# A change to a kernel

A Trainium2 kernel in raw Bass. Each change is traced through the code before it is run; then its result is given, and at the end why.

## The inputs

From the reference program:

~~~python
kernel_name = 'mk_adaln_d1_jaxref_r8_3e5533'
~~~

The reference program's inputs, by name, type and shape:

~~~text
L0_attn_x: float32 [2, 1024, 128]
L0_attn_Wq: float32 [256, 128]
L0_attn_Wk: float32 [256, 128]
L0_attn_Wv: float32 [1024, 128]
L0_attn_Wk_enc: float32 [256, 128]
L0_attn_Wv_enc: float32 [1024, 128]
L0_attn_Wout: float32 [128, 1024]
L0_ffn_W1: float32 [8, 128, 512]
L0_ffn_b1: float32 [8, 512]
L0_ffn_W2: float32 [8, 512, 128]
L0_ffn_b2: float32 [8, 128]
L0_ffn_Wr: float32 [128, 8]
L0_ffn_br: float32 [8]
L0_c: float32 [2, 128]
L0_wmod: float32 [128, 768]
~~~

## The kernel

This version passes the check below. Parts that the changes do not touch are left out, as marked.

~~~python
from contextlib import ExitStack
import concourse.bass as bass
from concourse import mybir
F32 = mybir.dt.float32
F16 = mybir.dt.float16
BF16 = mybir.dt.bfloat16
ACT = mybir.ActivationFunctionType
ALU = mybir.AluOpType
AX = mybir.AxisListType
P = 128
B, N, D = 2, 1024, 128
H, FD, HD = 16, 16, 64
ENC = 64
E, PF = 8, 512
PT = PF // P
TILES = B * N // P
BT = N // P
PAIRS = H // 2
NP = B * PAIRS
CH = 4
CT = TILES // CH
VW = 130
VROW = (2 * BT + 1) * VW
EPS = 1e-12
LN_EPS = 1e-5
SQ_SCALE = 0.25 * 2.0 ** -0.5
SQ_BIAS = 2.0 ** -0.5
A_BUFS = 4
S_BUFS = 2
LAG = 3
def _units():
    first = lambda s: [(0, 512, s, 0, 0), (512, 384, s, 1, 128), (896, 128, s, 3, 384)]
    full = lambda s, j: [(0, 512, s, j, 512), (512, 512, s, j + 1, 512)]
    last = lambda s: [(0, 512, s, 4, 512), (512, 384, s, 5, 640), (896, 128, s, 7, 896)]
    mid = [(0, 256, 0, 2, 256), (256, 256, 0, 6, 768), (512, 256, 1, 2, 256), (768, 256, 1, 6, 768)]
    enc = [(0, 512, None, "enc", 0), (512, 512, None, "enc", 512)]
    return [enc, first(0), first(1), mid, full(0, 0), full(0, 2), last(0), full(1, 0), full(1, 2), last(1)]
UNITS = _units()
NU = len(UNITS)
MASKED = (1, 2, 3, 6, 9)
DONE_AFTER = {3: [(0, 0), (1, 0)], 6: [(0, 1)], 9: [(1, 1)]}
GROUPS = [(0, 0), (1, 0), (0, 1), (1, 1)]
def adaln_block(nc, x, wqkT, wvT, woT, w1, b1T, w2, b2, wr, br, cT, wmod, ident, half_count, before, out):
    ctx = ExitStack()
    with ctx:
        def sb(name, shape, dt):
            return ctx.enter_context(nc.sbuf_tensor(name, shape, dt))
        def sem(name):
            return ctx.enter_context(nc.semaphore(name))
        xs = sb("xs", [P, TILES, D], F32)
        hTf = sb("hTf", [P, TILES * P], F32)
        hh = sb("hh", [P, TILES * P], F16)
        hl = sb("hl", [P, TILES * P], F16)
        ch = sb("ch", [P, TILES * P], F16)
        cl = sb("cl", [P, TILES * P], F16)
        WA = 3 * 256 + 3 * 1024
        wah = sb("wah", [P, WA], F16)
        wal = sb("wal", [P, WA], F16)
        Q0, K0, KE0, V0, VE0, O0 = 0, 256, 512, 768, 768 + 1024, 768 + 2048
# ... lines 60 to 63 left out
        C = sb("C", [P, NP, BT, 2, HD + 1], F32)
# ... lines 65 to 67 left out
        def view(byte, shape, dt):
            n = 1
            for s in shape:
                n *= s
            size = n * (4 if dt == F32 else 2)
            a = arena[:, byte // 4:(byte + size) // 4]
            if dt != F32:
                a = a.bitcast(dt)
            if len(shape) > 1:
                names = "abcd"[:len(shape)]
                a = a.rearrange(f"p ({' '.join(names)}) -> p {' '.join(names)}",
                                **{n_: s for n_, s in zip(names, shape)})
            return a
# ... lines 81 to 85 left out
        plain = {n_: view(8192 * i, [B, 2, N], F16) for i, n_ in enumerate(("qh", "ql", "kh", "kl"))}
        A32 = [view(4096 * i, [1024], F32) for i in range(A_BUFS)]
        Alo = [view(16384 + 2048 * i, [1024], F16) for i in range(A_BUFS)]
        SLOT = 9088
        qS = [view(24576 + SLOT * i, [N], F16) for i in range(2)]
        kS = [view(24576 + SLOT * i + 2048, [N + P], F16) for i in range(2)]
        vS = [view(24576 + SLOT * i + 4352, [VROW], F16) for i in range(2)]
# ... lines 93 to 97 left out
        G = [view(8192 * i, [PT, 512], F32) for i in range(2)]
        Glo = [view(16384 + 4096 * i, [PT, 512], F16) for i in range(2)]
        acc = view(32768, [TILES, D], F32)
        kenc_sb = hTf[:, 0:N].bitcast(F16).rearrange("p (b c s g t) -> p b c s g t", b=B, c=2, s=2, g=2)
        kenc = [[[kenc_sb[:, b, part, s] for s in range(2)] for part in range(2)] for b in range(B)]
        vencst = sb("vencst", [P, B, PAIRS, VW], F16)
        stats = view(30720 + 1024, [TILES, 6], F32)
# ... lines 105 to 114 left out
        zr = sb("zr", [P, 2, H], F32)
        wrs = sb("wrs", [P, E], F32)
        brs = sb("brs", [P, E], F32)
        bef = view(45568, [E, E], F32)
        b1s = sb("b1s", [P, E, PT], F32)
        b2s = view(45056, [D], F32)
# ... lines 121 to 126 left out
        ps = ctx.enter_context(nc.psum_tensor("ps", [P, 8, 512], F32))
        Sb = [ps[:, 2 * i:2 * i + 2, :].rearrange("p a b -> p (a b)") for i in range(2)]
        sQ = nc.dram_tensor("scratch_q", [B, P, PAIRS, N], F16, kind="Internal").ap()
        sK = nc.dram_tensor("scratch_k", [B, P, PAIRS, N], F16, kind="Internal").ap()
        sKE = nc.dram_tensor("scratch_k_enc", [B, P, PAIRS, P], F16, kind="Internal").ap()
        sV = nc.dram_tensor("scratch_v", [NP, P, VROW], F16, kind="Internal").ap()
        ld_c = sem("c_loaded"); ld_x = sem("x_loaded"); ld_wa = sem("attn_weights_loaded")
# ... lines 134 to 138 left out
        setup_done = sem("setup_done"); kenc_zero = sem("kenc_zeroed"); pool_turn = sem("pool_turn")
        st_done = sem("bn_stats_done"); agg_done = sem("bn_aggr_done")
# ... lines 141 to 147 left out
        enc_ps = sem("enc_products"); enc_hi = sem("enc_hi"); enc_lo = sem("enc_lo")
        slot = [sem("slot0_loaded"), sem("slot1_loaded")]
# ... lines 150 to 152 left out
        y_free = sem("y_bank_free")
        z_done = sem("z_done"); an_done = sem("normalized"); at_ps = sem("attn_transposed")
        at_hi = sem("attnT_hi"); at_lo = sem("attnT_lo"); o_ps = sem("out_products"); g_done = sem("gated")
        x1_done = sem("x1_done")
# ... lines 157 to 161 left out
        prj_c = sem("running_sums_out"); count_done = sem("half_counts_in_C"); chain = sem("vector_chain"); z0 = sem("den_ready"); dn_free = sem("down_bank_free")
        TOTAL_PRJ = 5 * 4
        def part_at(name, c, g):
            return plain[name][:, bass.ds(c // 2, 1), g, bass.ds((c % 2) * 512, 512)].rearrange("p a t -> p (a t)")
        def sums_at(c, i, half):
            at = C[:, bass.ds((c // 2) * PAIRS + 4 * half, 4), bass.ds((c % 2) * CT + i, 1), :, 0:HD]
            return at.rearrange("p n a s e -> p (n a) s e")
        block = ctx.enter_context(nc.Block())
        @block.sync
        def _(sp):
            sp.dma_start(cs[:], cT).then_inc(ld_c, 16)
            sp.dma_start(wms, wmod).then_inc(ld_c, 16)
            for q in range(4):
                sp.dma_start(xs[:, CT * q:CT * q + CT, :],
                             x[CT * q:CT * q + CT].rearrange("t p d -> p t d")).then_inc(ld_x, 16)
            sp.dma_start(id32[:], ident).then_inc(ld_k, 16)
            sp.dma_start(wst[:, 0:V0], wqkT).then_inc(ld_wa, 16)
            sp.dma_start(wst[:, V0:O0], wvT).then_inc(ld_wa, 16)
            sp.dma_start(wst[:, O0:WA], woT).then_inc(ld_wa, 16)
            sp.dma_start(ffs, w1).then_inc(ld_w1, 16)
            for dst, src in ((hc[:], half_count), (wrs[:], wr), (b1s[:], b1T)):
# ... lines 183 to 186 left out
            def store_v(c):
                for i in range(CT):
                    sp.wait_ge(prj_out, 12 * c + 4 + 2 * (i + 1))
                    b, t = c // 2, CT * (c % 2) + i
                    sp.dma_start(sV[PAIRS * b:PAIRS * (b + 1), :, 2 * VW * t:2 * VW * (t + 1)].rearrange("n p v -> p n v"),
                                 vst[:, i % 2]).then_inc(v_stored[i % 2], 16)
            def store_stack(b):
                for name, dst, rows in (("qh", sQ, (0, 2)), ("ql", sQ, (1, 3)), ("kh", sK, (0, 1)), ("kl", sK, (2, 3))):
                    for s in range(2):
                        for r in rows:
                            to = dst[b, 64 * s + 16 * r:64 * s + 16 * r + 16].rearrange("i (k g) t -> k i (g t)", g=2)
                            sp.dma_start(to, plain[name][64 * s:64 * s + 64, b].rearrange("p g t -> p (g t)"))\
                              .then_inc(stacked[b], 16)
            def store_encoder(b):
                sp.wait_ge(enc_lo, 2 * b + 1)
                for part, rows in ((0, (0, 1)), (1, (2, 3))):
                    for s in range(2):
                        for r in rows:
                            to = sKE[b, 64 * s + 16 * r:64 * s + 16 * r + 16].rearrange("i (k g) t -> k i (g t)", g=2)
                            sp.dma_start(to, kenc[b][part][s][64 * s:64 * s + 64].rearrange("p g t -> p (g t)"))\
                              .then_inc(stacked[b], 16)
                sp.wait_ge(enc_lo, 2 * b + 2)
                sp.dma_start(sV[PAIRS * b:PAIRS * (b + 1), :, 2 * VW * BT:VROW].rearrange("n p v -> p n v"), vencst[:, b]).then_inc(stacked[b], 16)
            sp.sem_inc(v_stored[0], 16)
            sp.sem_inc(v_stored[1], 16)
            for c in range(CH):
                store_v(c)
                if c % 2:
                    store_stack(c // 2)
            store_encoder(0)
            store_encoder(1)
            def load(n, hf):
                for dst, src in ((qS[hf], sQ), (kS[hf][:, 0:N], sK), (kS[hf][:, N:N + P], sKE)):
                    at = src[bass.ds(n // PAIRS, 1), :, bass.ds(n % PAIRS, 1), :]
                    sp.dma_start(dst, at.rearrange("a p n t -> (a p) (n t)")).then_inc(slot[hf], 16)
                sp.dma_start(vS[hf], sV[bass.ds(n, 1)].rearrange("a p t -> (a p) t")).then_inc(slot[hf], 16)
            STACK = 16 * (16 + 8 + 1)
            for hf in range(2):
                sp.wait_ge(v_stored[hf], 16 * (TILES // 2 + 1))
            for b in range(B):
                sp.wait_ge(stacked[b], STACK)
            sp.wait_ge(ff_split, 4)
            load(0, 0)
            load(1, 1)
            sp.dma_start(bef, before).then_inc(ld_b2, 16)
            for q in range(4):
                sp.dma_start(b2s[32 * q:32 * q + E, :], b2).then_inc(ld_b2, 16)
# ... lines 234 to 242 left out
        def _(gp):
# ... lines 244 to 249 left out
            for n, (ready, hi, lo) in enumerate(((ld_w1, w1h[:].rearrange("p e f -> p (e f)"), w1l[:].rearrange("p e f -> p (e f)")),
                                                 (ld_w2, w2h[:].rearrange("p e a d -> p (e a d)"), w2l[:].rearrange("p e a d -> p (e a d)")))):
                gp.wait_ge(ready, 16)
                gp.tensor_scalar(hi, ffs, 1.0, 0.0, ALU.mult, ALU.add).then_inc(ff_split, 1)
                gp.wait_ge(ff_split, 2 * n + 1)
                gp.tensor_tensor(lo, ffs, hi, ALU.subtract).then_inc(ff_split, 1)
            gp.wait_ge(clo_done, B)
            gp.memset(hTf[:, 0:N], 0.0).then_inc(kenc_zero, 1)
            def tri(ap, blocks):
                return nc.gpsimd.affine_select(out=ap, in_=ap, compare_op=ALU.is_ge, fill=0.0, base=0,
                                               pattern=[[0, blocks], [1, P]], channel_multiplier=-1)
            def squared(it, k):
                gp.wait_ge(sq_done, it * (2 * NU) + (k + 1))
                gp.sem_inc(pool_turn, 1)
            with gp.Fori(0, NP // 2) as it:
# ... lines 265 to 277 left out
            gp.sem_inc(an_done, 2)
            with gp.Fori(0, BT) as t:
                for b in range(B):
                    gp.wait_ge(z_done, t * 2 + (b + 1))
                    src = C[:, PAIRS * b:PAIRS * (b + 1), bass.ds(t, 1), :, 0:HD].rearrange("p n a s e -> p (n a) s e")
                    zz = zr[:, b, :].rearrange("p (n s) -> p n s", s=2)[:, :, :, None].to_broadcast([P, PAIRS, 2, HD])
                    gp.wait_ge(at_ps, t * 2 + (b + 1))
                    gp.sem_inc(pool_turn, 1)
                    gp.tensor_tensor(an[b].rearrange("p (n s) e -> p n s e", s=2), src, zz, ALU.mult).then_inc(an_done, 1)
        @block.scalar
        def _(act):
            act.wait_ge(ld_c, 32)
            nc.scalar.activation(scT[:], cs[:], ACT.Silu).then_inc(silu_done, 1)
            def stddev(k):
                act.wait_ge(var_done, k)
                nc.scalar.activation(rs[:, 1, :], rs[:, 0, :], ACT.Sqrt).then_inc(std_done, 1)
            def hidden_hi(k):
                with act.Fori(0, CH) as c:
                    act.wait_ge(hTf_done, CH * k + c + 1)
                    nc.scalar.activation(hh[:, bass.ds(c * 512, 512)], hTf[:, bass.ds(c * 512, 512)], ACT.Copy).then_inc(hh_done, 1)
# ... lines 298 to 301 left out
            for b in range(B):
                act.wait_ge(scan_done, b + 1)
                nc.scalar.activation(ch[:, N * b:N * b + N], cums, ACT.Copy, scale=0.5).then_inc(chi_done, 1)
            act.wait_ge(setup_done, 1)
            act.wait_ge(clo_done, B)
            act.wait_ge(count_done, 1)
            act.sem_inc(prj_c, 8)
            with act.Fori(0, CH) as c:
                for u in range(TOTAL_PRJ):
# ... lines 311 to 321 left out
                    else:
                        i, half = (u - 12) // 2, u % 2
                        nc.scalar.activation(sums_at(c, i, half), bank.rearrange("p (a s e) -> p a s e", a=4, s=2),
                                             ACT.Copy).then_inc(prj_c, 1)
            act.wait_ge(kenc_zero, 1)
            for b in range(B):
                act.wait_ge(enc_ps, 2 * b + 1)
                for s in range(2):
                    nc.scalar.activation(kenc_sb[:, b, 0, s, :, 64 * s:64 * s + 64],
                                         ps[:, 4, 0:128].rearrange("p (g t) -> p g t", g=2), ACT.Copy).then_inc(enc_hi, 1)
                act.wait_ge(enc_ps, 2 * b + 2)
                for s in range(2):
                    nc.scalar.activation(vencst[64 * s:64 * s + 64, b, :, 0:HD],
                                         ps[64 * s:64 * s + 64, 5, :].rearrange("p (a e) -> p a e", e=HD), ACT.Copy).then_inc(enc_hi, 1)
            nc.scalar.preload_act_table(ACT.Square)
            with act.Fori(0, NP // 2) as it:
                for k in range(2 * NU):
                    act.wait_ge(s_ready, it * (2 * NU) + (k + 1))
                    act.wait_ge(av_done, it * (2 * NU) + (k + 1))
                    nc.scalar.activation(A32[k % A_BUFS], Sb[k % S_BUFS], ACT.Square, bias=sqb[:, 0:1],
# ... lines 342 to 362 left out
        def _(v):
            step = [0]
            def link(ins):
                step[0] += 1
                ins.then_inc(chain, 1)
                v.wait_ge(chain, step[0])
            v.wait_ge(silu_done, 1)
            nc.vector.tensor_copy(scb, scT[:, :, None].to_broadcast([P, B, P])).then_inc(scb_done, 1)
            def statistics(k):
                if k == 0:
                    v.wait_ge(ld_x, 16 * CH)
                for t in range(TILES):
                    nc.vector.bn_stats(stats[:, t, :], xs[:, t, :]).then_inc(st_done, 1)
                for t in range(TILES):
                    v.wait_ge(st_done, TILES * k + t + 1)
                    nc.vector.bn_aggr(mv[:, t, :], stats[:, t, :]).then_inc(agg_done, 1)
                v.wait_ge(agg_done, TILES * (k + 1))
                nc.vector.tensor_scalar(rs[:, 0, :], mv[:, :, 1], LN_EPS, None, ALU.add).then_inc(var_done, 1)
                v.wait_ge(var_done, k + 1)
                v.wait_ge(std_done, k + 1)
                link(nc.vector.reciprocal(rs[:, 2, :], rs[:, 1, :]))
                link(nc.vector.tensor_tensor(rs[:, 3, :], rs[:, 2, :], rs[:, 2, :], ALU.mult))
                link(nc.vector.tensor_tensor(rs[:, 3, :], rs[:, 3, :], rs[:, 0, :], ALU.mult))
                link(nc.vector.tensor_scalar(rs[:, 3, :], rs[:, 3, :], -0.5, 1.5, ALU.mult, ALU.add))
                link(nc.vector.tensor_tensor(rs[:, 2, :], rs[:, 2, :], rs[:, 3, :], ALU.mult))
            def normalise(k, dst):
                for t in range(TILES):
                    last = nc.vector.tensor_scalar(dst[:, t, :], xs[:, t, :], mv[:, t, 0:1], rs[:, 2, t:t + 1],
                                                   ALU.subtract, ALU.mult)
                    if t % CT == CT - 1:
                        last.then_inc(xn_done, 1)
            def modulate(k):
                for c in range(CH):
                    v.wait_ge(tr_done, CH * k + c + 1)
                    b = c // 2
                    nc.vector.tensor_scalar(hTf[:, 512 * c:512 * c + 512], ps[:, 4 + c % 2, :],
                                            modT[:, 2 * k + 1, b:b + 1], modT[:, 2 * k, b:b + 1],
                                            ALU.mult, ALU.add).then_inc(hTf_done, 1)
            def hidden_lo(k):
                with v.Fori(0, CH) as c:
                    v.wait_ge(hh_done, CH * k + c + 1)
                    nc.vector.tensor_tensor(hl[:, bass.ds(c * 512, 512)], hTf[:, bass.ds(c * 512, 512)],
                                            hh[:, bass.ds(c * 512, 512)], ALU.subtract).then_inc(hl_done, 1)
# ... lines 406 to 423 left out
            for b in range(B):
# ... lines 425 to 427 left out
                nc.vector.tensor_tensor_scan(cums, hTf[:, N * b:N * b + N], hTf[:, N * b:N * b + N], 0.0,
                                             ALU.add, ALU.bypass).then_inc(scan_done, 1)
                v.wait_ge(chi_done, b + 1)
                nc.vector.scalar_tensor_tensor(out=cl[:, N * b:N * b + N], in0=cums, scalar=0.5,
                                               in1=ch[:, N * b:N * b + N], op0=ALU.mult, op1=ALU.subtract).then_inc(clo_done, 1)
            v.wait_ge(ld_k, 16 * 5)
            for n in range(NP):
                last = nc.vector.tensor_copy(C[:, n, :, :, HD], hc[:, :, None].to_broadcast([P, BT, 2]))
            last.then_inc(count_done, 1)
            v.wait_ge(setup_done, 1)
            with v.Fori(0, CH) as c:
                for u in range(12):
# ... lines 440 to 445 left out
                    elif u < 12:
# ... lines 447 to 449 left out
                        nc.vector.tensor_tensor(pair[:, :, :, HD + 1:2 * HD + 1], bank.rearrange("p (a s e) -> p a s e", a=4, s=2),
                                                pair[:, :, :, 0:HD], ALU.subtract).then_inc(prj_out, 1)
            for b in range(B):
                v.wait_ge(enc_hi, 4 * b + 2)
                for s in range(2):
                    last = nc.vector.tensor_tensor(kenc_sb[:, b, 1, s, :, 64 * s:64 * s + 64],
                                                   ps[:, 4, 0:128].rearrange("p (g t) -> p g t", g=2),
                                                   kenc_sb[:, b, 0, s, :, 64 * s:64 * s + 64], ALU.subtract)
                last.then_inc(enc_lo, 1)
                v.wait_ge(enc_hi, 4 * b + 4)
                for s in range(2):
                    last = nc.vector.tensor_tensor(vencst[64 * s:64 * s + 64, b, :, HD + 1:2 * HD + 1],
                                                   ps[64 * s:64 * s + 64, 5, :].rearrange("p (a e) -> p a e", e=HD),
                                                   vencst[64 * s:64 * s + 64, b, :, 0:HD], ALU.subtract)
                last.then_inc(enc_lo, 1)
            def low(it, k):
                if k % NU in MASKED or k % NU == 0:
                    n = sum(1 for j in range(k + 1) if j % NU in MASKED or j % NU == 0)
                    v.wait_ge(mk_done, it * (2 * (len(MASKED) + 1)) + n)
                else:
                    v.wait_ge(sq_done, it * (2 * NU) + (k + 1))
                a = A32[k % A_BUFS]
                hi = a.bitcast(BF16).rearrange("p (n two) -> p n two", two=2)[:, :, 1]
                nc.vector.tensor_tensor(Alo[k % A_BUFS], a, hi, ALU.subtract).then_inc(lo_done, 1)
            def evacuate(it, k):
                hf = k // NU
                v.wait_ge(av_done, it * (2 * NU) + (k + 1 + A_BUFS))
                for s, half in DONE_AFTER[k % NU]:
                    acc_c = C[:, bass.ds(it * 2 + hf, 1), 4 * half:4 * half + 4, s, :].rearrange("p a t e -> p (a t) e")
                    y = ps[:, 4 + 2 * s + half, 0:4 * (HD + 1)].rearrange("p (t e) -> p t e", t=4)
                    nc.vector.tensor_tensor(acc_c, y, acc_c, ALU.add).then_inc(y_free, 1)
# ... lines 481 to 489 left out
            with v.Fori(0, BT) as t:
                for b in range(B):
                    den = C[:, PAIRS * b:PAIRS * (b + 1), bass.ds(t, 1), :, HD].rearrange("p n a s -> p (n a) s")
                    if b == 0:
                        v.wait_ge(y_free, 4 * NP + 4)
                    v.wait_ge(an_done, t * 2 + (b + 1))
                    nc.vector.tensor_scalar(zr[:, b, :].rearrange("p (n s) -> p n s", s=2), den, EPS, None, ALU.add).then_inc(z0, 1)
                    v.wait_ge(z0, t * 2 + (b + 1))
                    nc.vector.reciprocal(zr[:, b, :], zr[:, b, :]).then_inc(z_done, 1)
                for b in range(B):
                    v.wait_ge(at_hi, t * 2 + (b + 1))
                    nc.vector.tensor_tensor(aTl[b].rearrange("p a t -> p (a t)"), Sb[b], aTh[b].rearrange("p a t -> p (a t)"),
                                            ALU.subtract).then_inc(at_lo, 1)
                for b in range(B):
                    xt = xs[:, bass.ds(t + BT * b, 1), :].rearrange("p a d -> p (a d)")
                    v.wait_ge(o_ps, t * 2 + (b + 1) + 2)
                    nc.vector.tensor_tensor(tmp[b], ps[:, 4 + b, 0:D], gate[:, b, :], ALU.mult).then_inc(g_done, 1)
                    v.wait_ge(g_done, t * 2 + (b + 1) + 2)
                    nc.vector.tensor_tensor(xt, xt, tmp[b], ALU.add).then_inc(x1_done, 1)
            v.wait_ge(x1_done, TILES)
            statistics(1)
# ... lines 511 to 547 left out
                def accumulate(e):
                    v.wait_ge(dn_ps, c * E + (e + 1) + 2)
                    v.wait_ge(dn_free, c * E + (e + 2))
                    for i in range(CT):
                        at = acc[:, bass.ds(c * CT + i, 1), :].rearrange("p a d -> p (a d)")
                        last = nc.vector.scalar_tensor_tensor(
                            out=at, in0=ps[:, 4 + e % 2, i * D:(i + 1) * D],
                            scalar=wts[:, bass.ds(c * CT + i, 1), e:e + 1].rearrange("p a b -> p (a b)"),
                            in1=at, op0=ALU.mult, op1=ALU.add)
                    last.then_inc(dn_free, 1)
# ... lines 558 to 573 left out
        def _(pe):
            mm = nc.tensor.matmul
            def three(dst, sh, sl, mh, ml):
                mm(dst, sh, mh, start=True, stop=False)
                mm(dst, sh, ml, start=False, stop=False)
                return mm(dst, sl, mh, start=False, stop=True)
            def transposes(k, src):
                for c in range(CH):
                    pe.wait_ge(xn_done, CH * k + c + 1)
                    if c >= 2:
                        pe.wait_ge(hTf_done, CH * k + c - 1)
                    for i in range(CT):
                        last = nc.tensor.transpose(ps[:, 4 + c % 2, i * P:(i + 1) * P], src[:, CT * c + i, :], id32[:])
                    last.then_inc(tr_done, 1)
# ... lines 588 to 599 left out
            pe.wait_ge(wa_lo, 1)
            pe.wait_ge(hl_done, CH)
            pe.wait_ge(clo_done, B)
            with pe.Fori(0, CH) as c:
                for u in range(TOTAL_PRJ):
                    if u < 4:
                        pe.wait_ge(prj_c, c * 8 + (u + 5))
                    elif u < 16:
                        pe.wait_ge(prj_out, c * 12 + (u - 3))
# ... lines 609 to 621 left out
            for b in range(B):
                if b:
                    pe.wait_ge(enc_lo, 2 * b - 1)
                t = slice(N * b, N * b + ENC)
                for g in range(2):
                    w = slice(KE0 + P * g, KE0 + P * (g + 1))
                    last = three(ps[:, 4, ENC * g:ENC * (g + 1)], wah[:, w], wal[:, w], hh[:, t], hl[:, t])
                last.then_inc(enc_ps, 1)
                if b:
                    pe.wait_ge(enc_lo, 2 * b)
                for s in range(2):
                    w = slice(VE0 + 512 * s, VE0 + 512 * (s + 1))
                    last = three(ps[64 * s:64 * s + 64, 5, :], hh[:, t], hl[:, t], wah[:, w], wal[:, w])
                last.then_inc(enc_ps, 1)
            def scores(it, k):
                hf, unit = (k // NU) % 2, UNITS[k % NU]
                if k % NU == 0:
                    pe.wait_ge(slot[hf], it * 64 + 64 * (1 + k // (2 * NU)))
                if k >= S_BUFS:
                    pe.wait_ge(sq_done, it * (2 * NU) + (k + 1 - S_BUFS))
                for off, w, s, j, q0 in unit:
                    rows = slice(0, P) if j == "enc" else slice(64 * s, 64 * s + 64)
                    cols = slice(N, N + P) if j == "enc" else slice(P * j, P * (j + 1))
                    last = mm(Sb[k % S_BUFS][:, off:off + w], kS[hf][rows, cols], qS[hf][rows, q0:q0 + w], start=True, stop=True)
                last.then_inc(s_ready, 1)
            def products(hf, k, blocks, first):
                a = A32[k % A_BUFS]
                hi = a.bitcast(BF16).rearrange("p (n two) -> p n two", two=2)[:, :, 1]
                for n, (off, s, j, i) in enumerate(blocks):
                    y = ps[:, 4 + 2 * s + i // 4, (i % 4) * (HD + 1):(i % 4 + 1) * (HD + 1)]
                    rows = slice(64 * s, 64 * s + 64) if j == "enc" else slice(0, P)
                    t = 2 * VW * BT if j == "enc" else VW * (2 * j + s)
                    vv = vS[hf][rows, t:t + VW]
                    one = dict(start=False, stop=True, skip_group_check=True)
                    mm(y, hi[rows, off:off + P], vv[:, 0:HD + 1], start=first and n == 0, stop=True, skip_group_check=True)
                    mm(y[:, 0:HD], hi[rows, off:off + P], vv[:, HD + 1:2 * HD + 1], **one)
                    last = mm(y, Alo[k % A_BUFS][rows, off:off + P], vv[:, 0:HD + 1], **one)
                return last
            def weighted(it, k):
                hf, kk = k // NU, k % NU
                pe.wait_ge(lo_done, it * (2 * NU) + (k + 1))
                if kk == 0:
                    for n, (s, half) in enumerate(GROUPS[:3]):
                        pe.wait_ge(y_free, it * 8 + (4 * hf + n + 1))
                        products(hf, k, [(512 * half + P * m, s, "enc", 4 * half + m) for m in range(4)], True)
                    return
                blocks = [(off + P * m, s, j, q0 // P + m) for off, w, s, j, q0 in UNITS[kk] for m in range(w // P)]
                last = products(hf, k, blocks, False)
                if kk == 1:
                    s, half = GROUPS[3]
                    pe.wait_ge(y_free, it * 8 + (4 * hf + 4))
                    last = products(hf, k - 1, [(512 * half + P * m, s, "enc", 4 * half + m) for m in range(4)], True)
                last.then_inc(av_done, 2 if kk == 1 else 1)
            pe.sem_inc(av_done, A_BUFS)
            for k in range(LAG):
# ... lines 677 to 687 left out
            with pe.Fori(0, BT) as t:
                for b in range(B):
                    pe.wait_ge(an_done, t * 2 + (b + 1) + 2)
# ... lines 691 to 723 left out
                def up(e):
                    for pt in range(PT):
                        pe.wait_ge(g_ok, c * (E * PT) + (e * PT + pt + 1))
                        w = slice(P * pt, P * (pt + 1))
                        three(ps[:, pt, :], w1h[:, e, w], w1l[:, e, w], hh[:, bass.ds(c * 512, 512)],
                              hl[:, bass.ds(c * 512, 512)]).then_inc(up_ps, 1)
                def down(e):
                    pe.wait_ge(dn_free, c * E + (e + 1))
                    pe.wait_ge(glo, c * (2 * E) + (2 * e + 2))
                    hi = G[e % 2].bitcast(BF16).rearrange("p a (n two) -> p a n two", two=2)[:, :, :, 1]
                    for i in range(CT):
                        bank, t = ps[:, 4 + e % 2, i * D:(i + 1) * D], slice(P * i, P * (i + 1))
                        for pt in range(PT):
                            mm(bank, hi[:, pt, t], w2h[:, e, pt, :], start=pt == 0, stop=False)
                            mm(bank, hi[:, pt, t], w2l[:, e, pt, :], start=False, stop=False)
                            last = mm(bank, Glo[e % 2][:, pt, t], w2h[:, e, pt, :], start=False, stop=pt == PT - 1)
                    last.then_inc(dn_ps, 1)
# ... lines 741 to 745 left out
def kernel(L0_attn_x, L0_attn_Wq, L0_attn_Wk, L0_attn_Wv, L0_attn_Wk_enc, L0_attn_Wv_enc, L0_attn_Wout,
# ... lines 747 to 751 left out
    def groups(w):
        return a(w).reshape(4, 2, 2, FD, D).transpose(4, 1, 2, 0, 3).reshape(D, 256)
# ... lines 754 to 775 left out
    for name, value in arrays.items():
        feed[name + "_dram"] = np.ascontiguousarray(value)
        args[name] = nc.dram_tensor(name + "_dram", value.shape, F32, kind="ExternalInput").ap()
    out = nc.dram_tensor("out_dram", (TILES, P, D), F32, kind="ExternalOutput").ap()
# ... lines 780 to 783 left out
~~~

## The check

Each version is built for the chip and then run in the instruction-level simulator with its race detector on. The run must end, and the outputs must be finite and agree with the reference within bounds. A version can fail by a data race, a semaphore race, a deadlock, NaN or inf, wrong values, a read of memory that it has not written, or a refusal by the build. The simulator fills memory that was never written with NaN and refuses most reads of bytes that still belong to an earlier tile.

## Change 1, to the kernel above

~~~diff
--- before.py
+++ after.py
@@ -20,7 +20,7 @@
 CH = 4
 CT = TILES // CH
 VW = 130
-VROW = (2 * BT + 1) * VW
+VROW = 2 * (BT + 1) * VW
 EPS = 1e-12
 LN_EPS = 1e-5
 SQ_SCALE = 0.25 * 2.0 ** -0.5
@@ -86,10 +86,11 @@
         plain = {n_: view(8192 * i, [B, 2, N], F16) for i, n_ in enumerate(("qh", "ql", "kh", "kl"))}
         A32 = [view(4096 * i, [1024], F32) for i in range(A_BUFS)]
         Alo = [view(16384 + 2048 * i, [1024], F16) for i in range(A_BUFS)]
-        SLOT = 9088
-        qS = [view(24576 + SLOT * i, [N], F16) for i in range(2)]
-        kS = [view(24576 + SLOT * i + 2048, [N + P], F16) for i in range(2)]
-        vS = [view(24576 + SLOT * i + 4352, [VROW], F16) for i in range(2)]
+        SLOT = 2 * (N + 2 * N + P + VROW)
+        SLOT0 = 49152 - 1024 - 2 * SLOT
+        qS = [view(SLOT0 + SLOT * i, [N], F16) for i in range(2)]
+        kS = [view(SLOT0 + SLOT * i + 2 * N, [2 * N + P], F16) for i in range(2)]
+        vS = [view(SLOT0 + SLOT * i + 2 * (3 * N + P), [VROW], F16) for i in range(2)]
         an = [view(4096 * i, [H, HD], F32) for i in range(2)]
         aTh = [view(8192 + 2048 * i, [PAIRS, P], F16) for i in range(2)]
         aTl = [view(12288 + 2048 * i, [PAIRS, P], F16) for i in range(2)]
@@ -101,7 +102,7 @@
         kenc_sb = hTf[:, 0:N].bitcast(F16).rearrange("p (b c s g t) -> p b c s g t", b=B, c=2, s=2, g=2)
         kenc = [[[kenc_sb[:, b, part, s] for s in range(2)] for part in range(2)] for b in range(B)]
         vencst = sb("vencst", [P, B, PAIRS, VW], F16)
-        stats = view(30720 + 1024, [TILES, 6], F32)
+        stats = view(31744, [TILES, 6], F32)
         mv = sb("mv", [P, TILES, 2], F32)
         rs = sb("rs", [P, 4, TILES], F32)
         cs = sb("cs", [P, B], F32)
@@ -112,12 +113,12 @@
         gtmp = view(8192 + WA * 4 + 6 * D * 4, [4, P], F32)
         hc = sb("hc", [P, BT], F32)
         sqb = sb("sqb", [P, 1], F32)
-        zr = sb("zr", [P, 2, H], F32)
+        zr = view(18432, [NP, BT, 2], F32)
         wrs = sb("wrs", [P, E], F32)
         brs = sb("brs", [P, E], F32)
-        bef = view(45568, [E, E], F32)
+        bef = view(48640, [E, E], F32)
         b1s = sb("b1s", [P, E, PT], F32)
-        b2s = view(45056, [D], F32)
+        b2s = view(48128, [D], F32)
         sco = view(0, [TILES, E], F32)
         rk = view(512, [TILES, E], F32)
         cmp2 = arena[:, 4096:4096 + 2048].rearrange("p (a b c) -> p a b c", a=2 * TILES, b=E)
@@ -130,13 +131,13 @@
         sK = nc.dram_tensor("scratch_k", [B, P, PAIRS, N], F16, kind="Internal").ap()
         sKE = nc.dram_tensor("scratch_k_enc", [B, P, PAIRS, P], F16, kind="Internal").ap()
         sV = nc.dram_tensor("scratch_v", [NP, P, VROW], F16, kind="Internal").ap()
-        ld_c = sem("c_loaded"); ld_x = sem("x_loaded"); ld_wa = sem("attn_weights_loaded")
+        ld_c = sem("c_loaded"); ld_x = [sem(f"x_loaded{q}") for q in range(CH)]; ld_wa = sem("attn_weights_loaded")
         ld_w1 = sem("w1_loaded"); ld_w2 = sem("w2_loaded"); ld_k = sem("consts_loaded"); ld_b2 = sem("b2_loaded")
         silu_done = sem("silu_done"); scb_done = sem("silu_broadcast")
         mod_ps = sem("mod_products"); mod_done = sem("mod_evacuated")
         gate_step = sem("gate_step"); gate_done = sem("gate_done")
         wa_hi = sem("wa_hi"); wa_lo = sem("wa_lo"); ff_split = sem("ffn_split")
-        setup_done = sem("setup_done"); kenc_zero = sem("kenc_zeroed"); pool_turn = sem("pool_turn")
+        setup_done = sem("setup_done"); kenc_zero = sem("kenc_zeroed"); pool_turn = sem("pool_turn"); enc_stored = sem("encoder_stored"); slot_zeroed = sem("slots_zeroed")
         st_done = sem("bn_stats_done"); agg_done = sem("bn_aggr_done")
         var_done = sem("var_plus_eps"); std_done = sem("std_done"); rstd_step = sem("rstd_step")
         xn_done = sem("xn_done"); tr_done = sem("transposed"); hTf_done = sem("hTf_done")
@@ -173,7 +174,7 @@
             sp.dma_start(wms, wmod).then_inc(ld_c, 16)
             for q in range(4):
                 sp.dma_start(xs[:, CT * q:CT * q + CT, :],
-                             x[CT * q:CT * q + CT].rearrange("t p d -> p t d")).then_inc(ld_x, 16)
+                             x[CT * q:CT * q + CT].rearrange("t p d -> p t d")).then_inc(ld_x[q], 16)
             sp.dma_start(id32[:], ident).then_inc(ld_k, 16)
             sp.dma_start(wst[:, 0:V0], wqkT).then_inc(ld_wa, 16)
             sp.dma_start(wst[:, V0:O0], wvT).then_inc(ld_wa, 16)
@@ -190,13 +191,6 @@
                     b, t = c // 2, CT * (c % 2) + i
                     sp.dma_start(sV[PAIRS * b:PAIRS * (b + 1), :, 2 * VW * t:2 * VW * (t + 1)].rearrange("n p v -> p n v"),
                                  vst[:, i % 2]).then_inc(v_stored[i % 2], 16)
-            def store_stack(b):
-                for name, dst, rows in (("qh", sQ, (0, 2)), ("ql", sQ, (1, 3)), ("kh", sK, (0, 1)), ("kl", sK, (2, 3))):
-                    for s in range(2):
-                        for r in rows:
-                            to = dst[b, 64 * s + 16 * r:64 * s + 16 * r + 16].rearrange("i (k g) t -> k i (g t)", g=2)
-                            sp.dma_start(to, plain[name][64 * s:64 * s + 64, b].rearrange("p g t -> p (g t)"))\
-                              .then_inc(stacked[b], 16)
             def store_encoder(b):
                 sp.wait_ge(enc_lo, 2 * b + 1)
                 for part, rows in ((0, (0, 1)), (1, (2, 3))):
@@ -204,27 +198,33 @@
                         for r in rows:
                             to = sKE[b, 64 * s + 16 * r:64 * s + 16 * r + 16].rearrange("i (k g) t -> k i (g t)", g=2)
                             sp.dma_start(to, kenc[b][part][s][64 * s:64 * s + 64].rearrange("p g t -> p (g t)"))\
-                              .then_inc(stacked[b], 16)
+                              .then_inc(enc_stored, 16)
                 sp.wait_ge(enc_lo, 2 * b + 2)
-                sp.dma_start(sV[PAIRS * b:PAIRS * (b + 1), :, 2 * VW * BT:VROW].rearrange("n p v -> p n v"), vencst[:, b]).then_inc(stacked[b], 16)
+                for s in range(2):
+                    rows, col = slice(64 * s, 64 * s + 64), VW * (2 * BT + s)
+                    sp.dma_start(sV[PAIRS * b:PAIRS * (b + 1), rows, col:col + VW].rearrange("n p v -> p n v"),
+                                 vencst[rows, b]).then_inc(enc_stored, 16)
             sp.sem_inc(v_stored[0], 16)
             sp.sem_inc(v_stored[1], 16)
+            store_encoder(0)
+            store_encoder(1)
             for c in range(CH):
                 store_v(c)
-                if c % 2:
-                    store_stack(c // 2)
-            store_encoder(0)
-            store_encoder(1)
             def load(n, hf):
-                for dst, src in ((qS[hf], sQ), (kS[hf][:, 0:N], sK), (kS[hf][:, N:N + P], sKE)):
-                    at = src[bass.ds(n // PAIRS, 1), :, bass.ds(n % PAIRS, 1), :]
+                lo, hi, V2 = slice(0, 64), slice(64, P), 2 * VW * BT
+                for dst, src, rows in ((qS[hf], sQ, slice(0, P)), (kS[hf][lo, 0:N], sK, lo), (kS[hf][hi, N:2 * N], sK, hi),
+                                       (kS[hf][:, 2 * N:], sKE, slice(0, P))):
+                    at = src[bass.ds(n // PAIRS, 1), rows, bass.ds(n % PAIRS, 1), :]
                     sp.dma_start(dst, at.rearrange("a p n t -> (a p) (n t)")).then_inc(slot[hf], 16)
-                sp.dma_start(vS[hf], sV[bass.ds(n, 1)].rearrange("a p t -> (a p) t")).then_inc(slot[hf], 16)
-            STACK = 16 * (16 + 8 + 1)
+                for rows, c0, c1 in ((slice(0, P), 0, V2), (lo, V2, V2 + VW), (hi, V2 + VW, V2 + 2 * VW)):
+                    sp.dma_start(vS[hf][rows, c0:c1], sV[bass.ds(n, 1), rows, c0:c1].rearrange("a p t -> (a p) t"))\
+                      .then_inc(slot[hf], 16)
+            sp.wait_ge(enc_stored, 16 * B * (8 + 2))
+            sp.wait_ge(slot_zeroed, 1)
             for hf in range(2):
                 sp.wait_ge(v_stored[hf], 16 * (TILES // 2 + 1))
             for b in range(B):
-                sp.wait_ge(stacked[b], STACK)
+                sp.wait_ge(stacked[b], 16 * 16)
             sp.wait_ge(ff_split, 4)
             load(0, 0)
             load(1, 1)
@@ -255,6 +255,24 @@
                 gp.tensor_tensor(lo, ffs, hi, ALU.subtract).then_inc(ff_split, 1)
             gp.wait_ge(clo_done, B)
             gp.memset(hTf[:, 0:N], 0.0).then_inc(kenc_zero, 1)
+            def store_stack(b):
+                for name, dst, rows in (("qh", sQ, (0, 2)), ("ql", sQ, (1, 3)), ("kh", sK, (0, 1)), ("kl", sK, (2, 3))):
+                    for s in range(2):
+                        for r in rows:
+                            to = dst[b, 64 * s + 16 * r:64 * s + 16 * r + 16].rearrange("i (k g) t -> k i (g t)", g=2)
+                            gp.dma_start(to, plain[name][64 * s:64 * s + 64, b].rearrange("p g t -> p (g t)"))\
+                              .then_inc(stacked[b], 16)
+            for b in range(B):
+                gp.wait_ge(prj_out, 12 * (2 * b + 1) + 4)
+                store_stack(b)
+            for b in range(B):
+                gp.wait_ge(stacked[b], 16 * 16)
+            for hf in range(2):
+                gp.memset(kS[hf][64:P, 0:N], 0.0)
+                gp.memset(kS[hf][0:64, N:2 * N], 0.0)
+                gp.memset(vS[hf][64:P, 2 * VW * BT:2 * VW * BT + VW], 0.0)
+                last = gp.memset(vS[hf][0:64, 2 * VW * BT + VW:VROW], 0.0)
+            last.then_inc(slot_zeroed, 1)
             def tri(ap, blocks):
                 return nc.gpsimd.affine_select(out=ap, in_=ap, compare_op=ALU.is_ge, fill=0.0, base=0,
                                                pattern=[[0, blocks], [1, P]], channel_multiplier=-1)
@@ -275,12 +293,12 @@
                         squared(it, k)
                         tri(a.rearrange("p (b c) -> p b c", b=2)[:, :, 0:P], 2)
                         tri(a[:, 896:1024].rearrange("p (b c) -> p b c", b=1), 1).then_inc(mk_done, 1)
-            gp.sem_inc(an_done, 2)
+            gp.wait_ge(z_done, 1)
             with gp.Fori(0, BT) as t:
                 for b in range(B):
-                    gp.wait_ge(z_done, t * 2 + (b + 1))
                     src = C[:, PAIRS * b:PAIRS * (b + 1), bass.ds(t, 1), :, 0:HD].rearrange("p n a s e -> p (n a) s e")
-                    zz = zr[:, b, :].rearrange("p (n s) -> p n s", s=2)[:, :, :, None].to_broadcast([P, PAIRS, 2, HD])
+                    zz = zr[:, PAIRS * b:PAIRS * (b + 1), bass.ds(t, 1), :].rearrange("p n a s -> p (n a) s")[:, :, :, None]\
+                        .to_broadcast([P, PAIRS, 2, HD])
                     gp.wait_ge(at_ps, t * 2 + (b + 1))
                     gp.sem_inc(pool_turn, 1)
                     gp.tensor_tensor(an[b].rearrange("p (n s) e -> p n s e", s=2), src, zz, ALU.mult).then_inc(an_done, 1)
@@ -302,6 +320,16 @@
             for b in range(B):
                 act.wait_ge(scan_done, b + 1)
                 nc.scalar.activation(ch[:, N * b:N * b + N], cums, ACT.Copy, scale=0.5).then_inc(chi_done, 1)
+            act.wait_ge(kenc_zero, 1)
+            for b in range(B):
+                act.wait_ge(enc_ps, 2 * b + 1)
+                for s in range(2):
+                    nc.scalar.activation(kenc_sb[:, b, 0, s, :, 64 * s:64 * s + 64],
+                                         ps[:, 4, 0:128].rearrange("p (g t) -> p g t", g=2), ACT.Copy).then_inc(enc_hi, 1)
+                act.wait_ge(enc_ps, 2 * b + 2)
+                for s in range(2):
+                    nc.scalar.activation(vencst[64 * s:64 * s + 64, b, :, 0:HD],
+                                         ps[64 * s:64 * s + 64, 5, :].rearrange("p (a e) -> p a e", e=HD), ACT.Copy).then_inc(enc_hi, 1)
             act.wait_ge(setup_done, 1)
             act.wait_ge(clo_done, B)
             act.wait_ge(count_done, 1)
@@ -323,16 +351,6 @@
                         i, half = (u - 12) // 2, u % 2
                         nc.scalar.activation(sums_at(c, i, half), bank.rearrange("p (a s e) -> p a s e", a=4, s=2),
                                              ACT.Copy).then_inc(prj_c, 1)
-            act.wait_ge(kenc_zero, 1)
-            for b in range(B):
-                act.wait_ge(enc_ps, 2 * b + 1)
-                for s in range(2):
-                    nc.scalar.activation(kenc_sb[:, b, 0, s, :, 64 * s:64 * s + 64],
-                                         ps[:, 4, 0:128].rearrange("p (g t) -> p g t", g=2), ACT.Copy).then_inc(enc_hi, 1)
-                act.wait_ge(enc_ps, 2 * b + 2)
-                for s in range(2):
-                    nc.scalar.activation(vencst[64 * s:64 * s + 64, b, :, 0:HD],
-                                         ps[64 * s:64 * s + 64, 5, :].rearrange("p (a e) -> p a e", e=HD), ACT.Copy).then_inc(enc_hi, 1)
             nc.scalar.preload_act_table(ACT.Square)
             with act.Fori(0, NP // 2) as it:
                 for k in range(2 * NU):
@@ -370,9 +388,10 @@
             nc.vector.tensor_copy(scb, scT[:, :, None].to_broadcast([P, B, P])).then_inc(scb_done, 1)
             def statistics(k):
                 if k == 0:
-                    v.wait_ge(ld_x, 16 * CH)
-                for t in range(TILES):
-                    nc.vector.bn_stats(stats[:, t, :], xs[:, t, :]).then_inc(st_done, 1)
+                    for t in range(TILES):
+                        if t % CT == 0:
+                            v.wait_ge(ld_x[t // CT], 16)
+                        nc.vector.bn_stats(stats[:, t, :], xs[:, t, :]).then_inc(st_done, 1)
                 for t in range(TILES):
                     v.wait_ge(st_done, TILES * k + t + 1)
                     nc.vector.bn_aggr(mv[:, t, :], stats[:, t, :]).then_inc(agg_done, 1)
@@ -430,6 +449,19 @@
                 v.wait_ge(chi_done, b + 1)
                 nc.vector.scalar_tensor_tensor(out=cl[:, N * b:N * b + N], in0=cums, scalar=0.5,
                                                in1=ch[:, N * b:N * b + N], op0=ALU.mult, op1=ALU.subtract).then_inc(clo_done, 1)
+            for b in range(B):
+                v.wait_ge(enc_hi, 4 * b + 2)
+                for s in range(2):
+                    last = nc.vector.tensor_tensor(kenc_sb[:, b, 1, s, :, 64 * s:64 * s + 64],
+                                                   ps[:, 4, 0:128].rearrange("p (g t) -> p g t", g=2),
+                                                   kenc_sb[:, b, 0, s, :, 64 * s:64 * s + 64], ALU.subtract)
+                last.then_inc(enc_lo, 1)
+                v.wait_ge(enc_hi, 4 * b + 4)
+                for s in range(2):
+                    last = nc.vector.tensor_tensor(vencst[64 * s:64 * s + 64, b, :, HD + 1:2 * HD + 1],
+                                                   ps[64 * s:64 * s + 64, 5, :].rearrange("p (a e) -> p a e", e=HD),
+                                                   vencst[64 * s:64 * s + 64, b, :, 0:HD], ALU.subtract)
+                last.then_inc(enc_lo, 1)
             v.wait_ge(ld_k, 16 * 5)
             for n in range(NP):
                 last = nc.vector.tensor_copy(C[:, n, :, :, HD], hc[:, :, None].to_broadcast([P, BT, 2]))
@@ -449,19 +481,6 @@
                         pair = vst[:, i % 2, 4 * half:4 * half + 4].rearrange("p a (s v) -> p a s v", s=2)
                         nc.vector.tensor_tensor(pair[:, :, :, HD + 1:2 * HD + 1], bank.rearrange("p (a s e) -> p a s e", a=4, s=2),
                                                 pair[:, :, :, 0:HD], ALU.subtract).then_inc(prj_out, 1)
-            for b in range(B):
-                v.wait_ge(enc_hi, 4 * b + 2)
-                for s in range(2):
-                    last = nc.vector.tensor_tensor(kenc_sb[:, b, 1, s, :, 64 * s:64 * s + 64],
-                                                   ps[:, 4, 0:128].rearrange("p (g t) -> p g t", g=2),
-                                                   kenc_sb[:, b, 0, s, :, 64 * s:64 * s + 64], ALU.subtract)
-                last.then_inc(enc_lo, 1)
-                v.wait_ge(enc_hi, 4 * b + 4)
-                for s in range(2):
-                    last = nc.vector.tensor_tensor(vencst[64 * s:64 * s + 64, b, :, HD + 1:2 * HD + 1],
-                                                   ps[64 * s:64 * s + 64, 5, :].rearrange("p (a e) -> p a e", e=HD),
-                                                   vencst[64 * s:64 * s + 64, b, :, 0:HD], ALU.subtract)
-                last.then_inc(enc_lo, 1)
             def low(it, k):
                 if k % NU in MASKED or k % NU == 0:
                     n = sum(1 for j in range(k + 1) if j % NU in MASKED or j % NU == 0)
@@ -487,15 +506,11 @@
                 evacuate(it, 2 * NU - 1)
             v.sem_inc(at_lo, 2)
             v.sem_inc(g_done, 2)
+            v.wait_ge(y_free, 4 * NP + 4)
+            nc.vector.tensor_scalar(zr[:], C[:, :, :, :, HD], EPS, None, ALU.add).then_inc(z0, 1)
+            v.wait_ge(z0, 1)
+            nc.vector.reciprocal(zr[:], zr[:]).then_inc(z_done, 1)
             with v.Fori(0, BT) as t:
-                for b in range(B):
-                    den = C[:, PAIRS * b:PAIRS * (b + 1), bass.ds(t, 1), :, HD].rearrange("p n a s -> p (n a) s")
-                    if b == 0:
-                        v.wait_ge(y_free, 4 * NP + 4)
-                    v.wait_ge(an_done, t * 2 + (b + 1))
-                    nc.vector.tensor_scalar(zr[:, b, :].rearrange("p (n s) -> p n s", s=2), den, EPS, None, ALU.add).then_inc(z0, 1)
-                    v.wait_ge(z0, t * 2 + (b + 1))
-                    nc.vector.reciprocal(zr[:, b, :], zr[:, b, :]).then_inc(z_done, 1)
                 for b in range(B):
                     v.wait_ge(at_hi, t * 2 + (b + 1))
                     nc.vector.tensor_tensor(aTl[b].rearrange("p a t -> p (a t)"), Sb[b], aTh[b].rearrange("p a t -> p (a t)"),
@@ -506,7 +521,8 @@
                     nc.vector.tensor_tensor(tmp[b], ps[:, 4 + b, 0:D], gate[:, b, :], ALU.mult).then_inc(g_done, 1)
                     v.wait_ge(g_done, t * 2 + (b + 1) + 2)
                     nc.vector.tensor_tensor(xt, xt, tmp[b], ALU.add).then_inc(x1_done, 1)
-            v.wait_ge(x1_done, TILES)
+                    v.wait_ge(x1_done, t * 2 + (b + 1))
+                    nc.vector.bn_stats(stats[:, bass.ds(t + BT * b, 1), :].rearrange("p a d -> p (a d)"), xt).then_inc(st_done, 1)
             statistics(1)
             normalise(1, xn2)
             modulate(1)
@@ -600,6 +616,20 @@
             pe.wait_ge(wa_lo, 1)
             pe.wait_ge(hl_done, CH)
             pe.wait_ge(clo_done, B)
+            for b in range(B):
+                if b:
+                    pe.wait_ge(enc_lo, 2 * b - 1)
+                t = slice(N * b, N * b + ENC)
+                for g in range(2):
+                    w = slice(KE0 + P * g, KE0 + P * (g + 1))
+                    last = three(ps[:, 4, ENC * g:ENC * (g + 1)], wah[:, w], wal[:, w], hh[:, t], hl[:, t])
+                last.then_inc(enc_ps, 1)
+                if b:
+                    pe.wait_ge(enc_lo, 2 * b)
+                for s in range(2):
+                    w = slice(VE0 + 512 * s, VE0 + 512 * (s + 1))
+                    last = three(ps[64 * s:64 * s + 64, 5, :], hh[:, t], hl[:, t], wah[:, w], wal[:, w])
+                last.then_inc(enc_ps, 1)
             with pe.Fori(0, CH) as c:
                 for u in range(TOTAL_PRJ):
                     if u < 4:
@@ -619,43 +649,27 @@
                         last = three(bank, xh[:, bass.ds(c * 512 + P * i, P)], xl[:, bass.ds(c * 512 + P * i, P)],
                                      wah[:, w:w + 512], wal[:, w:w + 512])
                     last.then_inc(prj_ps, 1)
-            for b in range(B):
-                if b:
-                    pe.wait_ge(enc_lo, 2 * b - 1)
-                t = slice(N * b, N * b + ENC)
-                for g in range(2):
-                    w = slice(KE0 + P * g, KE0 + P * (g + 1))
-                    last = three(ps[:, 4, ENC * g:ENC * (g + 1)], wah[:, w], wal[:, w], hh[:, t], hl[:, t])
-                last.then_inc(enc_ps, 1)
-                if b:
-                    pe.wait_ge(enc_lo, 2 * b)
-                for s in range(2):
-                    w = slice(VE0 + 512 * s, VE0 + 512 * (s + 1))
-                    last = three(ps[64 * s:64 * s + 64, 5, :], hh[:, t], hl[:, t], wah[:, w], wal[:, w])
-                last.then_inc(enc_ps, 1)
             def scores(it, k):
                 hf, unit = (k // NU) % 2, UNITS[k % NU]
                 if k % NU == 0:
-                    pe.wait_ge(slot[hf], it * 64 + 64 * (1 + k // (2 * NU)))
+                    pe.wait_ge(slot[hf], it * 112 + 112 * (1 + k // (2 * NU)))
                 if k >= S_BUFS:
                     pe.wait_ge(sq_done, it * (2 * NU) + (k + 1 - S_BUFS))
                 for off, w, s, j, q0 in unit:
-                    rows = slice(0, P) if j == "enc" else slice(64 * s, 64 * s + 64)
-                    cols = slice(N, N + P) if j == "enc" else slice(P * j, P * (j + 1))
-                    last = mm(Sb[k % S_BUFS][:, off:off + w], kS[hf][rows, cols], qS[hf][rows, q0:q0 + w], start=True, stop=True)
+                    col = 2 * N if j == "enc" else N * s + P * j
+                    last = mm(Sb[k % S_BUFS][:, off:off + w], kS[hf][:, col:col + P], qS[hf][:, q0:q0 + w], start=True, stop=True)
                 last.then_inc(s_ready, 1)
             def products(hf, k, blocks, first):
                 a = A32[k % A_BUFS]
                 hi = a.bitcast(BF16).rearrange("p (n two) -> p n two", two=2)[:, :, 1]
                 for n, (off, s, j, i) in enumerate(blocks):
                     y = ps[:, 4 + 2 * s + i // 4, (i % 4) * (HD + 1):(i % 4 + 1) * (HD + 1)]
-                    rows = slice(64 * s, 64 * s + 64) if j == "enc" else slice(0, P)
-                    t = 2 * VW * BT if j == "enc" else VW * (2 * j + s)
-                    vv = vS[hf][rows, t:t + VW]
+                    t = VW * (2 * (BT if j == "enc" else j) + s)
+                    vv = vS[hf][:, t:t + VW]
                     one = dict(start=False, stop=True, skip_group_check=True)
-                    mm(y, hi[rows, off:off + P], vv[:, 0:HD + 1], start=first and n == 0, stop=True, skip_group_check=True)
-                    mm(y[:, 0:HD], hi[rows, off:off + P], vv[:, HD + 1:2 * HD + 1], **one)
-                    last = mm(y, Alo[k % A_BUFS][rows, off:off + P], vv[:, 0:HD + 1], **one)
+                    mm(y, hi[:, off:off + P], vv[:, 0:HD + 1], start=first and n == 0, stop=True, skip_group_check=True)
+                    mm(y[:, 0:HD], hi[:, off:off + P], vv[:, HD + 1:2 * HD + 1], **one)
+                    last = mm(y, Alo[k % A_BUFS][:, off:off + P], vv[:, 0:HD + 1], **one)
                 return last
             def weighted(it, k):
                 hf, kk = k // NU, k % NU
@@ -687,7 +701,7 @@
             pe.sem_inc(o_ps, 2)
             with pe.Fori(0, BT) as t:
                 for b in range(B):
-                    pe.wait_ge(an_done, t * 2 + (b + 1) + 2)
+                    pe.wait_ge(an_done, t * 2 + (b + 1))
                     pe.wait_ge(at_lo, t * 2 + (b + 1))
                     for p in range(PAIRS):
                         last = nc.tensor.transpose(Sb[b][:, P * p:P * (p + 1)],
~~~

### Trace

1. Hunks in order.
 - `VROW` 2210 → 2340.
 - `SLOT` 9088 → 11080, `SLOT0`=25968; `kS` gets 2N+P columns.
 - `stats` is the same byte. `zr` moves to arena byte 18432. `bef`/`b2s` move to 48640/48128.
 - `ld_x` becomes four semaphores; `enc_stored` and `slot_zeroed` are new.
 - SP: `store_stack` leaves, the encoder stores come first, and `load` has 7 DMAs.
 - Pool: stack stores, waits, slot memsets; one `z_done` wait.
 - ScalarE, VectorE and TensorE: the encoder blocks (banks 4, 5) move ahead of the projections.
 - VectorE: one `zr` computation; `bn_stats` of the second norm sits in the output loop.
 - TensorE: full-row `scores` and `products`; slot count 112; `an_done` offset dropped.

2. Space. A slot is 2048 (q) + 4352 (k) + 4680 (v) = 11080 bytes. Slot 0 is 25968..37048 and slot 1 is 37048..48128. `b2s` is 48128..48640 and `bef` 48640..48896. `Alo` ends at 24576. These do not overlap; the arena's declaration is left out, and the expression `49152 - 1024 - 2 * SLOT` is consistent with 49152 bytes. Starts are multiples of 4, as `byte // 4` needs.

3. Are all slot bytes written before use? K rows 0..63, columns 0..1023 come from DMA and rows 64..127 from memset; the second N columns are the mirror. V encoder columns 2080..2209 have low rows loaded and high rows zeroed, 2210..2339 the reverse. `sV` rows are written by `vencst[rows, b]` at exactly those columns. Zero rows contribute nothing to the full-row matmuls, so the values agree with the old row slices.

4. Do the memsets hit live data? `kl` in `plain` is 24576..32768 and overlaps slot 0. Pool waits `stacked[b]` ≥ 256 for both b, and 4 names × 2 × 2 = 16 DMAs give 256. The second batch started at `prj_out` ≥ 40, the four q/k units of c=3 (36+4). All `plain` writes and reads precede. `ffs` is read by Pool itself, earlier; ScalarE waits for `kenc_zero`, raised by a later Pool memset, before its projection copies, and Pool's `prj_out` waits follow from those copies. `vst`'s placement is left out. `load` follows `sp.wait_ge(slot_zeroed, 1)`.

5. Counts. `enc_stored`: 2 × (8+2) DMAs × 16 = 320, equal to the wait. `slot`: 7 × 16 = 112 per load; `it` = 0 waits 112 and the look-ahead 224. `v_stored`: 16 initial plus 8 × 16 = 144, matching 16 × 9.

6. Can the early encoder block deadlock? Pool zeroes `kenc` after `clo_done` ≥ 2, which VectorE reaches before its encoder waits. ScalarE waits `kenc_zero`, then `enc_ps`. TensorE's first encoder products need `wa_lo`, `hl_done`, `clo_done` only. For b=1 it waits `enc_lo` 1 and 2, produced from `enc_hi` 2 and 4. No cycle shows. SP's first `enc_lo` wait, ≥ 1, is met before any projection store.

7. Do projections overwrite banks 4, 5 before encoder evacuation? The first projection waits `prj_c` ≥ 5. It comes from ScalarE's `sem_inc(prj_c, 8)` after `count_done`, which VectorE raises after both encoder low parts. Ordered.

8. `zr`: 512 bytes at 18432, in `Alo[1]`. The wait `y_free` ≥ 36 (4 initial plus 32) comes after the last `av_done`, so all `Alo` reads have finished. `v.wait_ge(z0, 1)` orders the in-place reciprocal, and Pool's `z_done` wait covers every later trip. All operands are in SBUF, legal for Pool.

9. `bn_stats` order is tiles 0, 8, 1, 9, ..., 7, 15, while `bn_aggr` tile 1 waits only 18. Tile 1 raises count 19: is that a stale read? Each later iteration waits `x1_done` from an add issued after the previous `bn_stats`. VectorE is strict FIFO, so `x1_done` 16 covers the first fifteen; tile 15 waits 32. It closes.

10. `stats` 31744..32128 lies in slot 0's K. TensorE reached `o_ps` after its score reads, as with the old placement; the final loads are left out.

11. Waits that went with the removed encoder blocks. In the old order TensorE, after projection unit 19 of c=3, ran encoder products. For b=1 it waited `enc_lo`, produced from `enc_hi`, raised by ScalarE after all its projection copies. Every projection bank was therefore evacuated before `scores(0, 0)`.

12. Which banks do the last units hold? The bank line is left out. Unit u waits for unit u−4 (`prj_out` ≥ u−3; `prj_c` ≥ 13 for the first unit of c=1, the copy of unit 16). So units 16..19 of the last trip are possibly unread when TensorE leaves the loop. The old code then wrote banks 4 and 5 for b=0 with no wait and passed, so those units are not in 4 or 5; four rotating banks 0..3 fit.

13. What now orders `scores(0, 0)`, writing banks 0, 1, and `scores(0, 1)`, writing 2, 3? k < `S_BUFS` skips `sq_done`. Only `slot[0]` ≥ 112 stands.
 - Its SP predecessors are `enc_stored`, `slot_zeroed`, `v_stored`, `stacked`, `ff_split`.
 - `v_stored` rests on `prj_out` ≤ 3·12+12 = 48, unit 11.
 - `slot_zeroed` rests on `stacked`, from `prj_out` 40.
 - None contains ScalarE's `prj_c` copies of units 16..19.
 - TensorE's own `prj_ps` increments say nothing of the reads.

14. Is there another edge? `s_ready` runs from TensorE to ScalarE, the wrong direction. `sq_done` starts at k=2. The printed part has no further `prj_c` wait; the lines after `for k in range(LAG):` are left out and the diff does not alter them. The Trainium skill's PSUM page says that TensorE writing a bank another engine reads must be guarded by semaphore per bank and quadrant, since the hardware does not arbitrate.

15. Could time alone hide it? The slot loads move about 1.4 MB after the last V store, so the copies will usually finish first. That is duration, not an ordering, and a detector that follows semaphores should report it.

16. Layout, counts, zero halves and the statistics order close. The fault left is the missing edge between ScalarE's last running-sum copies from PSUM and the first score matmuls into the same banks. The forecast is a data race in PSUM, with the hidden bank line and hidden prologue as the remaining doubt.

Verdict before the run: it fails with a data race (chance of passing: 30 in 100).

### Result

The version failed with a data race.

~~~text
PsumBankConflict: PSUM bank conflict (core 0): PE WRITE(ps) and the earlier Activation READ(ps) both use PSUM bank 0, partitions 0-31, and nothing orders them: the earlier instruction is Activation instruction #94 and engine PE is only synchronized with Activation instructions through #93.
Prior Instruction I-690 : ACT Activation out=[dt.float32@C_set:R[Activation_tmp_688][[16640, 128], [1040, 4], [65, 2], [1, 64]]] in=[dt.float32@ps_set:[[4096, 128], [1, 512]], 0, 1, 0] func=ActivationFunctionType.Copy  update:S[running_sums_out]++1
Current Instruction I-2369 :  PE Matmult wait:S[slot0_loaded]>=112 out=[dt.float32@ps_set:[[4096, 128], [1, 512]]] in=[dt.float16@arena_set+12984:[[24576, 128], [1, 512]], dt.float16@arena_set+16056:[[24576, 128], [1, 128]]] start_tensor_calc=True stop_tensor_calc=True tile_size=(128, 128) tile_position=(0, 0) 
~~~

## Trying a fix

Step 13 found it: the PE write behind `slot0_loaded` >= 112 is `scores(0, 0)`; Activation #94, updating `running_sums_out`, is a last-trip copy still reading bank 0. A repair can make TensorE wait for all copies: 8 + 4 × 8 = 40, once, before the prologue, covering banks 0..3.

~~~diff
--- before.py
+++ after.py
@@ -687,4 +687,5 @@
                     last = products(hf, k - 1, [(512 * half + P * m, s, "enc", 4 * half + m) for m in range(4)], True)
                 last.then_inc(av_done, 2 if kk == 1 else 1)
+            pe.wait_ge(prj_c, 8 * (CH + 1))
             pe.sem_inc(av_done, A_BUFS)
             for k in range(LAG):
~~~

`prj_c` starts at 8 and gains 8 per trip, so 40 includes the copy of the last unit; TensorE then follows every ScalarE read before any score write. ScalarE reaches those copies without needing a score, so no cycle arises. The waits inside the loop agree with 8 per trip. The remaining risk is a later fault that this one hid, in the rearranged normalisation or the placement of `zr`. Chance of passing: 84 in 100.

The patched version passed the check.

The run confirms the wait, in the simulator's check and not on a chip. It cures the fault and keeps every part of the change. It orders slightly more than it must: if the units rotate over banks 0..3, as the try assumed of a left-out line, `scores(0, 0)` needs only the copies out of banks 0 and 1, yet waits for the full count of 40. The forecast's feared later fault did not show.

## Why change 1 failed

The deciding rule is the message's bank conflict, and the Trainium skill's PSUM page agrees: the chip raises an error instead of arbitrating, and may return wrong data. Before the change, ScalarE's program order put `enc_hi` after the copies, and TensorE and SP both waited for the `enc_lo` that followed. Slot 0's loads probably outlast the copies, so harm on a given chip run is unclear (not run).

The trace in hindsight. The forecast was right, by the real cause. Steps 11 and 13 decided it.

Step 8 is false in two places. "512 bytes": `PAIRS` is 8 and `NP` 16, so `zr` takes 1024 bytes, still inside `Alo[1]`. "`y_free` ≥ 36 (4 initial plus 32)": the wait is for 68, 4 plus 64.

Step 15 is false on "about 1.4 MB": the seven slot 0 loads move 1,122,816 bytes, about 1.1 MB, because the zeroed halves are not loaded.

Step 12's four rotating banks were a guess about a left-out line; the message settles only bank 0. Step 14's doubt about the hidden prologue is settled by the message. The trace named no second fault, and the patched version showed none.

To carry over. When a block is moved ahead of a loop, list the semaphore edges it carried after that loop, and check that the next engine to use each PSUM bank is still ordered, directly or through other engines, after the last engine that used it, wherever both touch one quadrant.
